# Attention phase: the store of the last score tiles to DRAM moves from the sync queue to the scalar queue, and the sync slot is reordered around it

A Trainium2 kernel in raw Bass, reviewed for correctness before it was run.

## The reference

~~~python
import numpy as np
import jax
import jax.numpy as jnp
def _softmax(x, axis=-1):
    return jax.nn.softmax(x, axis=axis)
def _gelu(x):
    return jax.nn.gelu(x, approximate=True)
def _silu(x):
    return jax.nn.silu(x)
def _sigmoid(x):
    return jax.nn.sigmoid(x)
def _layernorm(x, axis=-1, eps=1e-05):
    m = jnp.mean(x, axis=axis, keepdims=True)
    v = jnp.var(x, axis=axis, keepdims=True)
    return (x - m) / jnp.sqrt(v + eps)
def _scatter_add(tgt, idx, src, axis=0):
    return tgt.at[idx].add(src)
def _segment_sum(src, seg, n):
    return jax.ops.segment_sum(src, seg, n)
kernel_name = 'mk_macaron_d1_jaxref_r4_e87e2b'
def setup_inputs(seed: int=0):
    np.random.seed(seed)
    _w = jnp.asarray
    def _L0_attn_setup():
        import jax, jax.numpy as jnp
        import numpy as np
        B, S, E = (2, 1024, 256)
        H, DQK, DV = (16, 64, 64)
        ROPE_BASE = 10000.0
        def _rope(t):
            D = t.shape[-1]
            inv_freq = 1.0 / ROPE_BASE ** (jnp.arange(0, D, 2, dtype=jnp.float32) / D)
            pos = jnp.arange(t.shape[2], dtype=jnp.float32)
            ang = pos[:, None] * inv_freq[None, :]
            cos = jnp.cos(ang)[None, None]
            sin = jnp.sin(ang)[None, None]
            t1, t2 = (t[..., :D // 2], t[..., D // 2:])
            return jnp.concatenate([t1 * cos - t2 * sin, t1 * sin + t2 * cos], axis=-1)
        key = jax.random.key(seed)
        ks = jax.random.split(key, 4)
        sE = 1.0 / np.sqrt(E)
        sV = 1.0 / np.sqrt(H * DV)
        return {'x': jax.random.normal(ks[0], (B, S, E), jnp.float32), 'Wq': jax.random.normal(ks[1], (E, H * DQK), jnp.float32) * sE, 'bq': jnp.zeros((H * DQK,), jnp.float32), 'Wkv': jax.random.normal(ks[2], (E, H * (DQK + DV)), jnp.float32) * sE, 'bkv': jnp.zeros((H * (DQK + DV),), jnp.float32), 'Wo': jax.random.normal(ks[3], (H * DV, E), jnp.float32) * sV, 'bo': jnp.zeros((E,), jnp.float32)}
    _L0_attn_in = _L0_attn_setup()
    def _L0_ffn_setup():
        import jax, jax.numpy as jnp
        import numpy as np
        B, L, D = (4, 512, 256)
        H = 16
        E = 16
        NS = 16
        S = NS // E
        F = 1024
        EPS = 1e-05
        def _layernorm(x, g, b):
            mu = jnp.mean(x, axis=-1, keepdims=True)
            var = jnp.mean(jnp.square(x - mu), axis=-1, keepdims=True)
            return (x - mu) * jax.lax.rsqrt(var + EPS) * g + b
        def _mha(q, k, v, Wq, bq, Wk, bk, Wv, bv, Wo, bo):
            Bq, Lq, Dm = q.shape
            dh = Dm // H
            qh = (q @ Wq + bq).reshape(Bq, Lq, H, dh)
            kh = (k @ Wk + bk).reshape(Bq, -1, H, dh)
            vh = (v @ Wv + bv).reshape(Bq, -1, H, dh)
            scores = jnp.einsum('bqhd,bkhd->bhqk', qh, kh) / jnp.asarray(np.sqrt(dh), q.dtype)
            attn = jax.nn.softmax(scores, axis=-1)
            out = jnp.einsum('bhqk,bkhd->bqhd', attn, vh).reshape(Bq, Lq, Dm)
            return out @ Wo + bo
        key = jax.random.key(seed)
        ks = jax.random.split(key, 32)
        s = 0.02
        d = {}
        d['x'] = jax.random.normal(ks[0], (B, L, D), jnp.float32)
        d['slot_query'] = jax.random.normal(ks[1], (1, NS, D), jnp.float32) * 0.01
        for i, nm in enumerate(['d_Wq', 'd_Wk', 'd_Wv', 'd_Wo']):
            d[nm] = jax.random.normal(ks[2 + i], (D, D), jnp.float32) * s
        for nm in ['d_bq', 'd_bk', 'd_bv', 'd_bo']:
            d[nm] = jnp.zeros((D,), jnp.float32)
        for i, nm in enumerate(['c_Wq', 'c_Wk', 'c_Wv', 'c_Wo']):
            d[nm] = jax.random.normal(ks[6 + i], (D, D), jnp.float32) * s
        for nm in ['c_bq', 'c_bk', 'c_bv', 'c_bo']:
            d[nm] = jnp.zeros((D,), jnp.float32)
        d['e_ln_g'] = jnp.ones((E, D), jnp.float32)
        d['e_ln_b'] = jnp.zeros((E, D), jnp.float32)
        d['e_W1'] = jax.random.normal(ks[10], (E, D, F), jnp.float32) * s
        d['e_b1'] = jnp.zeros((E, F), jnp.float32)
        d['e_Wg'] = jax.random.normal(ks[11], (E, D, F), jnp.float32) * s
        d['e_bg'] = jnp.zeros((E, F), jnp.float32)
        d['e_W2'] = jax.random.normal(ks[12], (E, F, D), jnp.float32) * s
        d['e_b2'] = jnp.zeros((E, D), jnp.float32)
        return d
    _L0_ffn_in = _L0_ffn_setup()
    _d = {'L0_attn_x': _L0_attn_in['x'], 'L0_attn_Wq': _L0_attn_in['Wq'], 'L0_attn_bq': _L0_attn_in['bq'], 'L0_attn_Wkv': _L0_attn_in['Wkv'], 'L0_attn_bkv': _L0_attn_in['bkv'], 'L0_attn_Wo': _L0_attn_in['Wo'], 'L0_attn_bo': _L0_attn_in['bo'], 'L0_ffn_slot_query': _L0_ffn_in['slot_query'], 'L0_ffn_d_Wq': _L0_ffn_in['d_Wq'], 'L0_ffn_d_Wk': _L0_ffn_in['d_Wk'], 'L0_ffn_d_Wv': _L0_ffn_in['d_Wv'], 'L0_ffn_d_Wo': _L0_ffn_in['d_Wo'], 'L0_ffn_d_bq': _L0_ffn_in['d_bq'], 'L0_ffn_d_bk': _L0_ffn_in['d_bk'], 'L0_ffn_d_bv': _L0_ffn_in['d_bv'], 'L0_ffn_d_bo': _L0_ffn_in['d_bo'], 'L0_ffn_c_Wq': _L0_ffn_in['c_Wq'], 'L0_ffn_c_Wk': _L0_ffn_in['c_Wk'], 'L0_ffn_c_Wv': _L0_ffn_in['c_Wv'], 'L0_ffn_c_Wo': _L0_ffn_in['c_Wo'], 'L0_ffn_c_bq': _L0_ffn_in['c_bq'], 'L0_ffn_c_bk': _L0_ffn_in['c_bk'], 'L0_ffn_c_bv': _L0_ffn_in['c_bv'], 'L0_ffn_c_bo': _L0_ffn_in['c_bo'], 'L0_ffn_e_ln_g': _L0_ffn_in['e_ln_g'], 'L0_ffn_e_ln_b': _L0_ffn_in['e_ln_b'], 'L0_ffn_e_W1': _L0_ffn_in['e_W1'], 'L0_ffn_e_b1': _L0_ffn_in['e_b1'], 'L0_ffn_e_Wg': _L0_ffn_in['e_Wg'], 'L0_ffn_e_bg': _L0_ffn_in['e_bg'], 'L0_ffn_e_W2': _L0_ffn_in['e_W2'], 'L0_ffn_e_b2': _L0_ffn_in['e_b2']}
    _x0 = _d['L0_attn_x']
    _d['L0_attn_x'] = jax.random.normal(jax.random.fold_in(jax.random.key(seed), 1), (16, 512, 256), dtype=_x0.dtype)
    del _x0
    return _d
def reference(L0_attn_x, L0_attn_Wq, L0_attn_bq, L0_attn_Wkv, L0_attn_bkv, L0_attn_Wo, L0_attn_bo, L0_ffn_slot_query, L0_ffn_d_Wq, L0_ffn_d_Wk, L0_ffn_d_Wv, L0_ffn_d_Wo, L0_ffn_d_bq, L0_ffn_d_bk, L0_ffn_d_bv, L0_ffn_d_bo, L0_ffn_c_Wq, L0_ffn_c_Wk, L0_ffn_c_Wv, L0_ffn_c_Wo, L0_ffn_c_bq, L0_ffn_c_bk, L0_ffn_c_bv, L0_ffn_c_bo, L0_ffn_e_ln_g, L0_ffn_e_ln_b, L0_ffn_e_W1, L0_ffn_e_b1, L0_ffn_e_Wg, L0_ffn_e_bg, L0_ffn_e_W2, L0_ffn_e_b2):
    def _L0_attn_ref(x, Wq, bq, Wkv, bkv, Wo, bo):
        import jax, jax.numpy as jnp
        import numpy as np
        B, S, E = (2, 1024, 256)
        H, DQK, DV = (16, 64, 64)
        ROPE_BASE = 10000.0
        def _rope(t):
            D = t.shape[-1]
            inv_freq = 1.0 / ROPE_BASE ** (jnp.arange(0, D, 2, dtype=jnp.float32) / D)
            pos = jnp.arange(t.shape[2], dtype=jnp.float32)
            ang = pos[:, None] * inv_freq[None, :]
            cos = jnp.cos(ang)[None, None]
            sin = jnp.sin(ang)[None, None]
            t1, t2 = (t[..., :D // 2], t[..., D // 2:])
            return jnp.concatenate([t1 * cos - t2 * sin, t1 * sin + t2 * cos], axis=-1)
        b, s, e = x.shape
        q = x @ Wq + bq
        kv = x @ Wkv + bkv
        k, v = jnp.split(kv, [H * DQK], axis=-1)
        q = _rope(q.reshape(b, s, H, DQK).transpose(0, 2, 1, 3))
        k = _rope(k.reshape(b, s, H, DQK).transpose(0, 2, 1, 3))
        v = v.reshape(b, s, H, DV).transpose(0, 2, 1, 3)
        scores = jnp.einsum('bhqd,bhkd->bhqk', q, k) * (1.0 / np.sqrt(DQK))
        causal = jnp.tril(jnp.ones((s, s), dtype=bool))
        scores = jnp.where(causal[None, None], scores, -jnp.inf)
        probs = jax.nn.softmax(scores, axis=-1)
        out = jnp.einsum('bhqk,bhkd->bhqd', probs, v)
        out = out.transpose(0, 2, 1, 3).reshape(b, s, H * DV)
        return out @ Wo + bo
    def _L0_ffn_ref(x, slot_query, d_Wq, d_Wk, d_Wv, d_Wo, d_bq, d_bk, d_bv, d_bo, c_Wq, c_Wk, c_Wv, c_Wo, c_bq, c_bk, c_bv, c_bo, e_ln_g, e_ln_b, e_W1, e_b1, e_Wg, e_bg, e_W2, e_b2):
        import jax, jax.numpy as jnp
        import numpy as np
        B, L, D = (4, 512, 256)
        H = 16
        E = 16
        NS = 16
        S = NS // E
        F = 1024
        EPS = 1e-05
        def _layernorm(x, g, b):
            mu = jnp.mean(x, axis=-1, keepdims=True)
            var = jnp.mean(jnp.square(x - mu), axis=-1, keepdims=True)
            return (x - mu) * jax.lax.rsqrt(var + EPS) * g + b
        def _mha(q, k, v, Wq, bq, Wk, bk, Wv, bv, Wo, bo):
            Bq, Lq, Dm = q.shape
            dh = Dm // H
            qh = (q @ Wq + bq).reshape(Bq, Lq, H, dh)
            kh = (k @ Wk + bk).reshape(Bq, -1, H, dh)
            vh = (v @ Wv + bv).reshape(Bq, -1, H, dh)
            scores = jnp.einsum('bqhd,bkhd->bhqk', qh, kh) / jnp.asarray(np.sqrt(dh), q.dtype)
            attn = jax.nn.softmax(scores, axis=-1)
            out = jnp.einsum('bhqk,bkhd->bqhd', attn, vh).reshape(Bq, Lq, Dm)
            return out @ Wo + bo
        Bx = x.shape[0]
        q = jnp.broadcast_to(slot_query, (Bx, NS, D))
        o = q + _mha(q, x, x, d_Wq, d_bq, d_Wk, d_bk, d_Wv, d_bv, d_Wo, d_bo)
        os = o.reshape(Bx, E, S, D)
        h = _layernorm(os, e_ln_g[None, :, None, :], e_ln_b[None, :, None, :])
        u = jax.nn.silu(jnp.einsum('besd,edf->besf', h, e_W1) + e_b1[None, :, None, :])
        g = jax.nn.silu(jnp.einsum('besd,edf->besf', h, e_Wg) + e_bg[None, :, None, :])
        y = jnp.einsum('besf,efd->besd', u * g, e_W2) + e_b2[None, :, None, :]
        o = o + y.reshape(Bx, NS, D)
        out = _mha(x, o, o, c_Wq, c_bq, c_Wk, c_bk, c_Wv, c_bv, c_Wo, c_bo)
        return out
    x = L0_attn_x
    x = x + 0.5 * _L0_ffn_ref(_layernorm(x, axis=-1), L0_ffn_slot_query, L0_ffn_d_Wq, L0_ffn_d_Wk, L0_ffn_d_Wv, L0_ffn_d_Wo, L0_ffn_d_bq, L0_ffn_d_bk, L0_ffn_d_bv, L0_ffn_d_bo, L0_ffn_c_Wq, L0_ffn_c_Wk, L0_ffn_c_Wv, L0_ffn_c_Wo, L0_ffn_c_bq, L0_ffn_c_bk, L0_ffn_c_bv, L0_ffn_c_bo, L0_ffn_e_ln_g, L0_ffn_e_ln_b, L0_ffn_e_W1, L0_ffn_e_b1, L0_ffn_e_Wg, L0_ffn_e_bg, L0_ffn_e_W2, L0_ffn_e_b2)
    x = x + _L0_attn_ref(_layernorm(x, axis=-1), L0_attn_Wq, L0_attn_bq, L0_attn_Wkv, L0_attn_bkv, L0_attn_Wo, L0_attn_bo)
    x = x + 0.5 * _L0_ffn_ref(_layernorm(x, axis=-1), L0_ffn_slot_query, L0_ffn_d_Wq, L0_ffn_d_Wk, L0_ffn_d_Wv, L0_ffn_d_Wo, L0_ffn_d_bq, L0_ffn_d_bk, L0_ffn_d_bv, L0_ffn_d_bo, L0_ffn_c_Wq, L0_ffn_c_Wk, L0_ffn_c_Wv, L0_ffn_c_Wo, L0_ffn_c_bq, L0_ffn_c_bk, L0_ffn_c_bv, L0_ffn_c_bo, L0_ffn_e_ln_g, L0_ffn_e_ln_b, L0_ffn_e_W1, L0_ffn_e_b1, L0_ffn_e_Wg, L0_ffn_e_bg, L0_ffn_e_W2, L0_ffn_e_b2)
    return x
_drawn_inputs = setup_inputs
def setup_inputs(seed=0):
    import zlib
    import numpy as np
    out = dict(_drawn_inputs(seed))
    spreads = {'L0_attn_bq': (0.0, 0.59),
     'L0_attn_bkv': (0.0, 0.1),
     'L0_attn_bo': (0.0, 0.1),
     'L0_ffn_d_bq': (0.0, 0.8),
     'L0_ffn_d_bk': (0.0, 0.8),
     'L0_ffn_d_bv': (0.0, 0.8),
     'L0_ffn_d_bo': (0.0, 0.72),
     'L0_ffn_c_bq': (0.0, 0.8),
     'L0_ffn_c_bk': (0.0, 0.8),
     'L0_ffn_c_bv': (0.0, 0.1),
     'L0_ffn_c_bo': (0.0, 0.1),
     'L0_ffn_e_ln_g': (1.0, 0.6),
     'L0_ffn_e_ln_b': (0.0, 0.8),
     'L0_ffn_e_b1': (0.0, 0.8),
     'L0_ffn_e_bg': (0.0, 0.8),
     'L0_ffn_e_b2': (0.0, 0.8)}
    factors = {'L0_ffn_slot_query': 8.0,
     'L0_ffn_d_Wq': 8.0,
     'L0_ffn_d_Wk': 8.0,
     'L0_ffn_d_Wv': 8.0,
     'L0_ffn_d_Wo': 8.0,
     'L0_ffn_c_Wq': 8.0,
     'L0_ffn_c_Wk': 8.0,
     'L0_ffn_c_Wv': 4.481,
     'L0_ffn_e_W1': 8.0,
     'L0_ffn_e_Wg': 8.0,
     'L0_ffn_e_W2': 8.0}
    for name, (base, spread) in spreads.items():
        noise = np.random.default_rng([zlib.crc32(name.encode()), seed]).standard_normal(out[name].shape)
        drawn = base * np.exp(spread * noise) if base else spread * noise
        out[name] = jnp.asarray(drawn.astype(out[name].dtype))
    for name, factor in factors.items():
        out[name] = (out[name] * factor).astype(out[name].dtype)
    return out
~~~

## The kernel before

This version passed the check below.

Parts that the change does not touch are left out, as marked.

~~~python
from contextlib import ExitStack
import numpy as np
import concourse.bass as bass
from concourse import mybir
F32 = mybir.dt.float32
F32R = mybir.dt.float32r
BF16 = mybir.dt.bfloat16
ALU = mybir.AluOpType
ACT = mybir.ActivationFunctionType
AX = mybir.AxisListType
P = 128
B, S, D = 16, 512, 256
TT = S // P
DC = D // P
FH, FDH = 16, 16
NS = 16
HS = FH * NS
HPC = P // FDH
NE, F = 16, 1024
FK = F // P
AH, ADH = 16, 64
AW = AH * ADH
PAIRS = AH // 2
QUAD = 32
EPS = 1e-5
MASKED = -3.0e38
# ... lines 27 to 38 left out
class Setup:
    QUERIES_MM, MATRIX_MM, TURN_MM = 1, 2, 3
    QUERIES, BLOCKS, MATRIX, TURNED = DC, 2 * DC, 2 * DC + 2, 2 * DC + 3
# ... lines 42 to 153 left out
def dispatch_phase(nc, io, g, sem, f, x_dram, xt_dram, xt_out, at_all, ring, x_ready, x0, xt0):
# ... lines 155 to 161 left out
    xt_mm, xt_s = c("xt_mm", DC), c("xt", DC, DC)
    score_mm, max_s, bias_s, exp_s, recip_s, p_s = (
        c("score_mm", DC, DC), c("max", DC), c("bias", DC), c("exp", DC, DC), c("recip", 1), c("p", DC))
    pt_mm, pt_s, at_mm, at_s = c("pt_mm", 2, 4), c("pt", 2, 2), c("at_mm", 1, NB), c("at", 1, 2)
    with ExitStack() as s:
        sb = lambda nm, sh: s.enter_context(nc.sbuf_tensor(name(nm), sh, F32))
        pb = lambda nm, sh: s.enter_context(nc.psum_tensor(name(nm), sh, F32))
# ... lines 169 to 219 left out
        def _(dve):
# ... lines 221 to 239 left out
            def scale(v):
                dve.wait_ge(exp_s.sem, exp_s.at(v.u, DC))
                nc.vector.reciprocal(rinv[:], sums[:]).then_inc(recip_s.sem, 1)
                dve.wait_ge(recip_s.sem, recip_s.at(v.u, 1))
# ... lines 244 to 289 left out
        def _(pe):
# ... lines 291 to 301 left out
            def scores(v):
                pe.wait_ge(xt_s.sem, xt_s.at(v.u, DC))
                pe.wait_ge(exp_s.sem, exp_s.at(v.u, 0))
                for m in range(DC):
                    for c in range(DC):
# ... lines 307 to 349 left out
        def _(act):
            for at, credit in ((xt_s, DC), (exp_s, DC), (pt_s, 2)):
                act.sem_inc(at.sem, credit)
            def copy_x(v):
# ... lines 354 to 359 left out
            def exps(v, m):
                act.wait_ge(pt_mm.sem, pt_mm.at(v.u, -2))
                act.wait_ge(bias_s.sem, bias_s.at(v.u, m + 1))
                nc.scalar.activation(prob[:, v.par, m, :], ps_s[:, m, :], ACT.Exp, bias=ebias[:, m:m + 1],
                                     accum_out=sums[:, m:m + 1]).then_inc(exp_s.sem, 1)
            def copy_p(v):
                act.wait_ge(at_mm.sem, at_mm.at(v.u, 0))
# ... lines 367 to 385 left out
def expert_phase(nc, io, g, sem, f, at_all, kT, vT, ring, x_dram, xt_dram, x0, xt0):
    name = lambda x: f"ex{f}_{x}"
    one = lambda x: sem(f"ex_{x}")
    NP, UP, DOWN = NE // 2, ExpertRing.UP, ExpertRing.DOWN
# ... lines 390 to 396 left out
    with ExitStack() as s:
        sb = lambda nm, sh: s.enter_context(nc.sbuf_tensor(name(nm), sh, F32))
        pb = lambda nm, sh: s.enter_context(nc.psum_tensor(name(nm), sh, F32))
# ... lines 400 to 665 left out
class Ahead:
    NAMES, QUARTER = "qkvo", 512
# ... lines 668 to 747 left out
COMBINE_X, COMBINE_T = 4, 2
def combine_loads(sem):
    return [sem(f"com_x_in{i}") for i in range(COMBINE_X)], [sem(f"com_xt_in{i}") for i in range(COMBINE_T)]
def combine_phase(nc, io, g, sem, f, x_dram, xt_dram, out_dram, kT, vT, x0, xt0):
# ... lines 752 to 754 left out
    W, NB, RX, RT = 2, 4, COMBINE_X, COMBINE_T
# ... lines 756 to 759 left out
    u_mm, u_s, q_mm, q_s = c("u_mm", 1, 1), c("u", 1, 1), c("q_mm", DC), c("q", DC, DC)
    s_mm, max_s, sub_s, exp_s, sum_s, rec_s, p_s = (
        c(x, 2, credit) for x, credit in (("s_mm", 2), ("max", 0), ("sub", 2), ("exp", 0), ("sum", 0), ("rec", 0), ("p", 0)))
    pt_mm, pt_s, o_mm, o_s = c("pt_mm", 2, 2), c("pt", 2, 1), c("o_mm", 2, 1), c("o", 2, 2)
    unit = lambda k, i: Unit(NB, k, i)
    with ExitStack() as s:
        sb = lambda nm, sh: s.enter_context(nc.sbuf_tensor(name(nm), sh, F32))
        pb = lambda nm, sh: s.enter_context(nc.psum_tensor(name(nm), sh, F32))
# ... lines 768 to 830 left out
        def _(dve):
# ... lines 832 to 840 left out
            def scale(v, h):
                dve.wait_ge(exp_s.sem, exp_s.at(v.u, h + 1))
                pr = heads(prob[:, h])
                nc.vector.tensor_reduce(sm[:], pr, AX.X, ALU.add).then_inc(sum_s.sem, 1)
# ... lines 845 to 982 left out
        def _(act):
# ... lines 984 to 992 left out
            def exps(v, h):
                act.wait_ge(sub_s.sem, sub_s.at(v.u, h + 1))
                act.wait_ge(pt_mm.sem, pt_mm.at(v.u, h - 1))
                nc.scalar.activation(prob[:, h], s1[:, h], ACT.Exp).then_inc(exp_s.sem, 1)
            def copy_p(v, h):
                act.wait_ge(pt_mm.sem, pt_mm.at(v.u, h + 1))
# ... lines 999 to 1020 left out
def attention_phase(nc, io, g, sem, x_dram, out_dram, r_dram, last_dram, x_ready, ffn_sems, next_in, xin, xres, spare):
    NP = PAIRS
    NEAR, QB = TT - 2, P // QUAD
    FAR = {TT - 1: 0, TT - 2: TT}
    NF = 2 * TT - 1
    WIDTH = [NEAR * P - kb * P for kb in range(NEAR)]
    OFF = {}
    TURNS = [[(hh, kb) for hh in range(2)] for kb in range(NEAR)]
# ... lines 1029 to 1035 left out
    FULL = sum(WIDTH)
    XRES, BIAS, X_LOAD, X_STATS, X_MOMENTS, X_NORM, X_TURN = 7, 0, 0, 1, 3, 4, 5
    OUT0, LEAD, AHEAD = 4, 4, 7
    WIDE, SPLIT, MIDDLE = range(3)
    MAX_AT = (3, 4, 3, 1)
# ... lines 1041 to 1048 left out
    swap_s = [c(f"swap{i}", 32 * NP) for i in range(2)]
    s_mm, mask_s, max_s, exp_s = c("s_mm", 4 * NP), c("mask", 3 * NP), c("max", 4 * NP), c("exp", 8 * NP)
    inv_s, row_s, spread_s = c("inv", 2 * NP), c("row", 16 * NP), c("spread", 32 * NP)
    pt_mm, pta_s, pv_mm = c("pt_mm", NEAR * NP), c("pta", NEAR * NP), c("pv_mm", NP)
    put_s, got_s, turn_s = c("put", 16 * NP), c("got", 64 * NP), c("turn", NP)
    on_s, ohi_s, olo_s = c("on", NP), c("ohi", NP), c("olo", NP)
    v_mm, v_s, wo_mm, xb_s, xo_s = c("v_mm", NP), c("v", NP), c("wo_mm", NP, 1), c("xb", TT), c("xo", NP, 1)
    PLACE = [slice(o, o + (qt + 1) * P) for qt, o in enumerate((0, P))]
    def need(eng, cnt, j, value):
        if isinstance(j, int) and j * cnt.per + value + cnt.credit <= 0:
            return
        eng.wait_ge(cnt.sem, cnt.at(j, value))
    def need_held(eng, cnt, j, value):
        if isinstance(j, int) and j * cnt.per + value + cnt.credit <= 0:
            return
        hold(g, eng, cnt.sem, cnt.at(j, value))
    class Slot:
        def __init__(self, j, p, first, last):
            self.j, self.p, self.first, self.last = j, p, first, last
            self.at = p % NP
        def has(self, q):
            return (q >= 0 or not self.first) and (q < NP or not self.last)
        def values(self):
            if self.at == X_TURN:
                return [u for u in (self.p + 1, self.p + 2) if self.has(u)]
            if self.at == X_TURN + 1:
                return []
            return [self.p + 1] if self.has(self.p + 1) else []
        def output(self):
            return self.p >= OUT0 or not self.first
    def program(eng, slot):
        for p in range(-2, LEAD):
            slot(Slot(0, p, True, False))
        with eng.Fori(0, (B - 2) // AHEAD) as k:
            for i in range(AHEAD):
                for p in range(LEAD, NP):
                    slot(Slot(k * AHEAD + i, p, False, False))
                for p in range(LEAD):
                    slot(Slot(k * AHEAD + (i + 1), p, False, False))
        for p in range(LEAD, NP):
            slot(Slot(B - 2, p, False, False))
        for p in range(NP + LEAD):
            slot(Slot(B - 1, p, False, True))
    with ExitStack() as s:
        sb = lambda nm, sh, dt=F32: s.enter_context(nc.sbuf_tensor(n(nm), sh, dt))
        pb = lambda nm, sh: s.enter_context(nc.psum_tensor(n(nm), sh, F32))
        split = lambda i: [t[:].rearrange("p (c n) -> p c n", c=(PAIRS if i == 3 else DC)) for t in g.wide[2 * i:2 * i + 2]]
        wq, wk, wv, wo = (split(i) for i in range(4))
        cos, sin = g.cos, g.sin
        bqs, bk, bvc = g.bqs, g.bk, sb("bvc", [P, PAIRS])
        bo = sb("bo", [P, D])
        masked = sb("masked", [P, P], BF16)
        acc = sb("acc", [P, TT, D])
        stats, mv, veps, rstd, shift = sb("st", [P, TT, 6]), sb("mv", [P, TT, 2]), sb("ve", [P, TT]), sb("rs", [P, TT]), sb("shift", [P, TT])
        xT = g.xT
        v = sb("v_sb", [P, 2, TT, 2 * P])
        z, zs = sb("z_sb", [P, 2, 2, S]), sb("zs", [P, 2, 2, S])
        qk = [[sb(f"{w}T_{x}", [P, 2, S], F32R) for x in ("hi", "lo")] for w in "qk"]
        prob, far = sb("prob", [P, 2, 2, FULL]), sb("far", [P, 2, QB, 2, NF, QUAD])
        got, farT = sb("got", [P, QB, 2 * NF, QUAD]), sb("farT", [P, 2 * NF, P])
        nmax, sums = sb("nmax", [P, 2, TT, 2]), sb("sums", [P, 2, 2, TT])
        rsum, rsumT = sb("rsum", [P, QUAD]), sb("rsumT", [P, QUAD])
        probT = sb("probT", [P, 2 * FULL])
        R = sb("R", [P, 2, P // QUAD, TT, QUAD])
        oT = [sb(f"oT_{x}", [P, 2, 2, S], F32R) for x in ("hi", "lo")]
        ps_w, ps_x, ps_m = pb("ps_w", [P, 2, S]), pb("ps_x", [P, 2, S]), pb("ps_m", [P, 2, S // 2])
        ps_z = [pb(f"ps_z{i}", [P, S]) for i in range(2)]
        mix_bank = pb("ps_p", [P, S])
        scores_of = lambda qt: (ps_x[:, :, 0:P], ps_m[:], ps_x[:, :, P:S], ps_w[:])[qt]
        v_bank = lambda u: ps_z[1 if u % NP == X_TURN + 2 else 0]
        near = (probT[:, 0:START[1]], spare)
        out_bank = lambda w: mix_bank if (w + OUT0) % NP == X_TURN else ps_z[1]
        raw_wo = far[:].rearrange("p m b h a c -> p (m b h a c)")[:, 0:2048].rearrange("p (c n) -> p c n", c=PAIRS)
        of_head = lambda hh: slice(hh * ADH, (hh + 1) * ADH)
        block = s.enter_context(nc.Block())
        def products(ps, lhs, rhs):
            terms = [(a, b, ch) for a, b in ((0, 0), (0, 1), (1, 0)) for ch in range(len(lhs[0]))]
            for i, (a, b, ch) in enumerate(terms):
                last = nc.tensor.matmul(ps, lhs[a][ch], rhs[b][ch], start=(i == 0), stop=(i == len(terms) - 1))
            return last
        @block.sync
        def _(sp):
            tiles = lambda dram, j: dram[j].rearrange("(i p) d -> p i d", p=P)
            for dst, src in ((masked[:], io["masked"]), (bo[:], io["a_bo"])):
                sp.dma_start(dst, src).then_inc(tab_in, 16)
            sp.dma_start(raw_wo, io["a_Wo"].rearrange("(c p) n -> p c n", p=P)).then_inc(tab_in, 16)
            sp.dma_start(bvc[:], io["a_bv"][0].rearrange("(q p) -> p q", p=P), allow_slow_non_contiguous=True).then_inc(tab_in, 16)
            for h, value in x_ready:
                sp.wait_ge(h, value)
            def swap(j, u):
                for part in z_s:
                    need_held(sp, part, j, u + 1)
                for at in range(0, P, 32):
                    sp.dma_start(zs[at:at + 32, u % 2], z[at ^ 32:(at ^ 32) + 32, u % 2]).then_inc(swap_s[u % 2].sem, 16)
            def rows(j, u):
                need_held(sp, inv_s, j, 2 * u + 2)
                need_held(sp, spread_s, j, 32 * u)
                sp.dma_start(r_dram[u % 2], rsumT[:]).then_inc(row_s.sem, 16)
            def spread(j, u):
                need_held(sp, row_s, j, 16 * (u + 1))
                need_held(sp, on_s, j, u - 1)
                blocks = r_dram[u % 2].rearrange("(b c) r -> b (c r)", c=QUAD)
                for hh in range(2):
                    sp.dma_start(R[of_head(hh), u % 2].rearrange("p b t r -> p b (t r)"),
                                 bcast(blocks[:, hh * P:(hh + 1) * P], 0, ADH)).then_inc(spread_s.sem, 16)
            def put(j, u):
                need_held(sp, exp_s, j, 8 * u + 4)
                need_held(sp, got_s, j, 64 * (u - 1))
                sp.dma_start(last_dram[u % 2], far[:, u % 2].rearrange("p b h a c -> p (b h a c)")).then_inc(put_s.sem, 16)
            def get(j, u):
                need_held(sp, put_s, j, 16 * (u + 1))
                need_held(sp, turn_s, j, u)
                blocks = last_dram[u % 2].rearrange("(t r) (k n) -> k r t n", r=QUAD, k=QB)
                for kb in range(QB):
                    sp.dma_start(got[kb * QUAD:(kb + 1) * QUAD].rearrange("r t a c -> r t (a c)"), blocks[kb]).then_inc(got_s.sem, 16)
            def slot(t):
                j, p = t.j, t.p
                if t.has(p + 2):
                    swap(j, p + 2)
                if t.has(p - 1):
                    rows(j, p - 1)
                    get(j, p - 1)
                if t.has(p):
                    put(j, p)
                if t.has(p - 1):
                    spread(j, p - 1)
                if t.first and p == 0:
                    sp.dma_start(xres[:], tiles(x_dram, j)).then_inc(xres_in.sem, 16)
                if p == XRES:
                    need_held(sp, xo_s, j, 2)
                    if t.last:
                        need_held(sp, out_s, 1, 16)
                        sp.dma_start(xres[:], tiles(out_dram, 1)).then_inc(next_in, 16)
                    else:
                        sp.dma_start(xres[:], tiles(x_dram, j + 1)).then_inc(xres_in.sem, 16)
                if p == X_LOAD:
                    need_held(sp, xt_mm, j, DC)
                    if t.last:
                        need_held(sp, out_s, 0, 16)
                    sp.dma_start(xin[:], tiles(out_dram, 0) if t.last else tiles(x_dram, j + 1)).then_inc(x_in.sem, 16)
                if t.first and p == BIAS + 1:
                    for h in ffn_sems:
                        sp.sem_clear(h)
                if p == OUT0 - 1 and not t.first:
                    need_held(sp, xo_s, j, 0)
                    sp.dma_start(tiles(out_dram, j - 1), acc[:]).then_inc(out_s.sem, 16)
                if p == NP + OUT0 - 1:
                    need_held(sp, xo_s, j, NP)
                    sp.dma_start(tiles(out_dram, j), acc[:]).then_inc(out_s.sem, 16)
            program(sp, slot)
        @block.gpsimd
        def _(pool):
            def rotate(j, u, i):
                m = u % 2
                if i == 1:
                    pool.wait_ge(swap_s[m].sem, swap_s[m].at(j, 64 * (u // 2 + 1)))
                nc.gpsimd.tensor_tensor(z[:, m, i, :], z[:, m, i, :], cos[:], ALU.mult)
                nc.gpsimd.tensor_tensor(zs[:, m, i, :], zs[:, m, i, :], sin[:], ALU.mult).then_inc(sin_s[i].sem, 1)
                pool.wait_ge(sin_s[i].sem, sin_s[i].at(j, u + 1))
                nc.gpsimd.tensor_tensor(z[:, m, i, :], z[:, m, i, :], zs[:, m, i, :], ALU.add).then_inc(sum_s[i].sem, 1)
            def key_low(j, u):
                pool.wait_ge(hi_s[1].sem, hi_s[1].at(j, u + 1))
                hi, lo = qk[1]
                nc.gpsimd.tensor_tensor(lo[:, u % 2, :], z[:, u % 2, 1, :], hi[:, u % 2, :].bitcast(F32), ALU.subtract)\
                    .then_inc(lo_s[1].sem, 1)
            def residual(j, i):
                pool.wait_ge(xres_in.sem, xres_in.at(j, 16))
                nc.gpsimd.tensor_tensor(xres[:, i, :], xres[:, i, :], bo[:], ALU.add).then_inc(xb_s.sem, 1)
            def slot(t):
                j, p = t.j, t.p
                if t.has(p + 1):
                    rotate(j, p + 1, 1)
                    if p == X_NORM:
                        layernorm_rstd(nc, g, pool, mv, veps, rstd, TT, mom_s, veps_s, rstd_s, j + 1)
                    if t.first and p == -1:
                        pool.sem_inc(sin_s[0].sem, 1)
                        pool.wait_ge(sum_s[0].sem, 1)
                    else:
                        rotate(j, p + 1, 0)
                    key_low(j, p + 1)
                if t.first and p == BIAS:
                    pool.wait_ge(bo_s, 1)
                if p in (BIAS + 1, BIAS + 2):
                    for i in range(2):
                        residual(j, 2 * (p - BIAS - 1) + i)
            pool.wait_ge(rope_in, 16 * 16)
            program(pool, slot)
        @block.vector
        def _(dve):
            dve.sem_inc(xo_s.sem, 1)
            def statistics(j, tiles):
                dve.wait_ge(x_in.sem, x_in.at(j, 16))
                for i in tiles:
                    nc.vector.bn_stats(stats[:, i, :], xin[:, i, :]).then_inc(stats_s.sem, 1)
            def moments(j):
                hold(g, dve, stats_s.sem, stats_s.at(j, TT))
                for i in range(TT):
                    nc.vector.bn_aggr(mv[:, i, :], stats[:, i, :]).then_inc(mom_s.sem, 1)
            def recentre(j):
                dve.wait_ge(rstd_s.sem, rstd_s.at(j, 1))
                nc.vector.scalar_tensor_tensor(shift[:], mv[:, :, 0], -1.0, rstd[:], ALU.mult, ALU.mult).then_inc(stats_s.sem, 1)
            def x_low(j):
                for ch in range(DC):
                    dve.wait_ge(xhi_s.sem, xhi_s.at(j, ch + 1))
                    nc.vector.tensor_tensor(xT[1][:, ch, :], ps_z[ch][:], xT[0][:, ch, :].bitcast(F32), ALU.subtract)\
                        .then_inc(xlo_s.sem, 1)
            def result(j, w):
                grp, half = w // 2, w % 2
                t = slice(2 * half, 2 * half + 2)
                dve.wait_ge(wo_mm.sem, wo_mm.at(j, w + 1))
                if grp % 4 == 0:
                    dve.wait_ge(xb_s.sem, xb_s.at(j, TT * (w // NP + 1)))
                    dve.wait_ge(out_s.sem, out_s.at(j, 16 * (w // NP)))
                src = xres if grp % 4 == 0 else acc
                nc.vector.tensor_tensor(acc[:, t, :], out_bank(w)[:].rearrange("p (t d) -> p t d", t=2), src[:, t, :], ALU.add)\
                    .then_inc(xo_s.sem, 1)
            def query_low(j, u):
# ... lines 1266 to 1287 left out
            def reciprocals(j, p):
                dve.wait_ge(exp_s.sem, exp_s.at(j, 8 * p + 8))
                nc.vector.reciprocal(rsum[:, 0:2 * TT], sums[:, p % 2].rearrange("p h t -> p (h t)")).then_inc(inv_s.sem, 1)
                dve.wait_ge(inv_s.sem, inv_s.at(j, 2 * p + 1))
                need(dve, row_s, j, 16 * p)
                nc.vector.transpose(rsumT[:], rsum[:]).then_inc(inv_s.sem, 1)
            def turn(j, p):
                dve.wait_ge(got_s.sem, got_s.at(j, 64 * (p + 1)))
                need(dve, pv_mm, j, p)
                nc.vector.transpose(farT[:].rearrange("p a (t r) -> p t a r", r=QUAD), got[:]).then_inc(turn_s.sem, 1)
            def divide(j, p):
                dve.wait_ge(pv_mm.sem, pv_mm.at(j, p + 1))
                dve.wait_ge(spread_s.sem, spread_s.at(j, 32 * (p + 1)))
                by_block = mix_bank[:].rearrange("p (t b r) -> p t b r", t=TT, r=QUAD)
                nc.vector.tensor_tensor(by_block, by_block, R[:, p % 2].rearrange("p b t r -> p t b r"), ALU.mult).then_inc(on_s.sem, 1)
            def low_part(j, p):
                dve.wait_ge(ohi_s.sem, ohi_s.at(j, p + 1))
                at = (p // 2) % 2, p % 2
                nc.vector.tensor_tensor(oT[1][:, at[0], at[1], :], mix_bank[:], oT[0][:, at[0], at[1], :].bitcast(F32), ALU.subtract)\
                    .then_inc(olo_s.sem, 1)
            def slot(t):
                j, p = t.j, t.p
                turning = p == X_TURN and not t.last
                if t.has(p):
                    largest(j, p, WIDE)
                if t.has(p - 1):
                    reciprocals(j, p - 1)
                if t.has(p):
                    largest(j, p, SPLIT)
                if t.has(p - 2):
                    divide(j, p - 2)
                if t.has(p):
                    largest(j, p, MIDDLE)
                if t.first and p == -1:
                    first_queries()
                    output_bias()
                early = p == X_TURN + 1 and not t.first
                if early:
                    result(j, p - OUT0)
                if t.has(p + 1):
                    query_low(j, p + 1)
                if p == X_TURN and t.has(p - 2):
                    low_part(j, p - 2)
                if turning:
                    x_low(j + 1)
                if t.output() and not early:
                    result(j, p - OUT0)
                if p != X_TURN and t.has(p - 2):
                    low_part(j, p - 2)
                if p in (X_STATS, X_STATS + 1):
                    statistics(j + 1, range(2 * (p - X_STATS), 2 * (p - X_STATS) + 2))
                if p == X_MOMENTS:
                    moments(j + 1)
                if p == X_NORM:
                    recentre(j + 1)
                if t.has(p - 1):
                    turn(j, p - 1)
            nc.vector.memset(rsum[:], 0.0).then_inc(cos_s, 1)
            dve.wait_ge(tab_in, 16 * 4)
            dve.wait_ge(rope_in, 16 * 16)
            program(dve, slot)
        @block.scalar
        def _(act):
            act.sem_inc(out_s.sem, 16)
            def x_high(j, ch):
                act.wait_ge(xt_mm.sem, xt_mm.at(j, ch + 1))
                nc.scalar.copy(xT[0][:, ch, :], ps_z[ch][:]).then_inc(xhi_s.sem, 1)
            def normalise(j, tiles):
                act.wait_ge(stats_s.sem, stats_s.at(j, TT + 1))
                for i in tiles:
                    nc.scalar.activation(xin[:, i, :], xin[:, i, :], ACT.Identity, bias=shift[:, i:i + 1], scale=rstd[:, i:i + 1]).then_inc(xn_s.sem, 1)
            def evacuate(j, u, i):
                act.wait_ge(z_mm[i].sem, z_mm[i].at(j, u + 1))
                need(act, lo_s[i], j, u - 1)
                at = u % NP
                nc.scalar.activation(z[:, u % 2, i, :], ps_z[i][:], ACT.Identity, bias=(bqs, bk)[i][:, at:at + 1],
                                     scale=(ADH ** -0.5, 1.0)[i]).then_inc(z_s[i].sem, 1)
            def high(j, u, i):
                act.wait_ge(sum_s[i].sem, sum_s[i].at(j, u + 1))
                need(act, s_mm, j, 4 * (u - 1))
                nc.scalar.copy(qk[i][0][:, u % 2, :], z[:, u % 2, i, :]).then_inc(hi_s[i].sem, 1)
            def exps(j, p, qt):
                if qt in FAR:
                    need(act, put_s, j, 16 * (p - 1))
                else:
                    need(act, pt_mm, j, NEAR * (p - 1))
                need(act, inv_s, j, 2 * (p - 1))
                act.wait_ge(max_s.sem, max_s.at(j, 4 * p + MAX_AT[qt]))
                for hh in range(2):
                    src = scores_of(qt)[:, hh, :]
                    if qt not in FAR:
                        dst = prob[:, p % 2, hh, PLACE[qt]]
                    else:
                        dst = far[:, p % 2, :, hh, FAR[qt]:FAR[qt] + qt + 1].rearrange("p b k c -> p k b c")
                        src = src.rearrange("p (k b c) -> p k b c", b=QB, c=QUAD)
                    nc.scalar.activation(dst, src, ACT.Exp,
                                         bias=nmax[:, p % 2, qt, hh:hh + 1],
                                         accum_out=sums[:, p % 2, hh, qt:qt + 1]).then_inc(exp_s.sem, 1)
            def values(j, u):
                ck, half = u // 2, u % 2
                act.wait_ge(v_mm.sem, v_mm.at(j, u + 1))
                need(act, pv_mm, j, 2 * (ck - 2) + 2)
                nc.scalar.copy(v[:, ck % 2, 2 * half:2 * half + 2, :], v_bank(u)[:].rearrange("p (t n) -> p t n", t=2))\
                    .then_inc(v_s.sem, 1)
            def copy_near(j, p):
                need(act, pv_mm, j, p - 1)
                act.wait_ge(pt_mm.sem, pt_mm.at(j, NEAR * p + 1))
                nc.scalar.copy(near[p % 2], ps_z[1][:]).then_inc(pta_s.sem, 1)
            def copy_next(j, p):
                need(act, pv_mm, j, p)
                act.wait_ge(pt_mm.sem, pt_mm.at(j, NEAR * p + 2))
                nc.scalar.copy(probT[:, START[1]:START[2]], ps_z[1][:, 0:START[2] - START[1]]).then_inc(pta_s.sem, 1)
            def high_part(j, p):
                act.wait_ge(on_s.sem, on_s.at(j, p + 1))
                need(act, wo_mm, j, 2 * (p // 2) - 2)
                nc.scalar.copy(oT[0][:, (p // 2) % 2, p % 2, :], mix_bank[:]).then_inc(ohi_s.sem, 1)
            def slot(t):
                j, p = t.j, t.p
                turning, norm = p == X_TURN, p == X_NORM
                if t.has(p + 2):
                    evacuate(j, p + 2, 0)
                    evacuate(j, p + 2, 1)
                if t.has(p + 1):
                    high(j, p + 1, 1)
                if turning:
                    normalise(j + 1, (2,))
                if t.has(p - 1):
                    copy_near(j, p - 1)
                if t.has(p):
                    exps(j, p, 3)
                if turning:
                    normalise(j + 1, (3,))
                if t.has(p + 1):
                    high(j, p + 1, 0)
                if t.has(p - 1):
                    copy_next(j, p - 1)
                if t.has(p):
                    exps(j, p, 2)
                if t.has(p - 2):
                    high_part(j, p - 2)
                for u in t.values()[0:1]:
                    values(j, u)
                for u in t.values()[1:]:
                    values(j, u)
                if turning and not t.last:
                    x_high(j + 1, 0)
                    x_high(j + 1, 1)
                if t.has(p):
                    exps(j, p, 1)
                    exps(j, p, 0)
                if norm:
                    normalise(j + 1, (0, 1))
            program(act, slot)
        @block.tensor
        def _(pe):
            pe.sem_inc(wo_mm.sem, 1)
            def transpose_x(j, ch):
                pe.wait_ge(xn_s.sem, xn_s.at(j, TT))
                pe.wait_ge(v_s.sem, v_s.at(j, ch - 1))
                for i in range(TT):
                    last = nc.tensor.transpose(ps_z[ch][:, i * P:(i + 1) * P], xin[:, i, ch * P:(ch + 1) * P], g.ident[:])
                last.then_inc(xt_mm.sem, 1)
            def output_bias():
                pe.wait_ge(tab_in, 16 * 4)
                for q in range(PAIRS):
                    last = nc.tensor.matmul(mix_bank[:, 0:D], bvc[:, q:q + 1].broadcast_to([P, P]), raw_wo[:, q, :],
                                            start=(q == 0), stop=(q == PAIRS - 1))
                last.then_inc(bo_mm, 1)
            def project(t, u, i):
                j, at = t.j, u % NP
                if at == 0:
                    pe.wait_ge(xlo_s.sem, xlo_s.at(j, DC * (u // NP + 1)))
                elif i == 0:
                    if at == 1:
                        need(pe, z_s[0], j, u)
                    else:
                        need(pe, v_s, j, u - 1)
                else:
                    need(pe, xo_s, j, u - 2 - OUT0)
                    if t.first:
                        need(pe, z_s[1], j, u)
                    if t.first or t.p == LEAD:
                        need(pe, pta_s, j, NEAR * (u - 3))
                w = (wq, wk)[i]
                products(ps_z[i][:], [[part[:, ch, at * P:(at + 1) * P] for ch in range(DC)] for part in w],
                         [[part[:, ch, :] for ch in range(DC)] for part in xT]).then_inc(z_mm[i].sem, 1)
            def values(t, u, half):
                ck, side, second = u // 2, u % 2, v_bank(u) is ps_z[1]
                if half == 0:
                    part = z_s[1 if second else 0]
                    pe.wait_ge(part.sem, part.at(t.j, u + (1 if second else 2) if t.has(u + 1) else u + 1))
                    if second:
                        pe.wait_ge(pta_s.sem, pta_s.at(t.j, NEAR * t.p))
                cols = slice((ck % 4) * 2 * P, (ck % 4 + 1) * 2 * P)
                at = slice((2 * side + half) * P, (2 * side + half + 1) * P)
                out = products(v_bank(u)[:, half * 2 * P:(half + 1) * 2 * P], [[part[:, ch, at] for ch in range(DC)] for part in xT],
                               [[part[:, ch, cols] for ch in range(DC)] for part in wv])
                if half == 1:
                    out.then_inc(v_mm.sem, 1)
            def scores(j, p):
                for part in lo_s:
                    pe.wait_ge(part.sem, part.at(j, p + 1))
                q, k = qk
                def product(ps, hh, qt, m, wide):
                    a, b = ((0, 0), (0, 1), (1, 0))[m]
                    return nc.tensor.matmul(ps, q[a][of_head(hh), p % 2, qt * P:(qt + 1) * P], k[b][of_head(hh), p % 2, 0:wide],
                                            start=(m == 0), stop=(m == 2))
                def shared(second):
                    for m in range(3):
                        product(ps_x[:, 1 - second, 0:2 * P], 1 - second, 0, m, 2 * P)
                        last = product(ps_m[:, second, :], second, 1, m, 2 * P)
                    last.then_inc(s_mm.sem, 1)
                need(pe, exp_s, j, 8 * p)
                shared(0)
                for m in range(3):
                    for hh in range(2):
                        last = product(ps_w[:, hh, :], hh, 3, m, S)
                last.then_inc(s_mm.sem, 1)
                pe.wait_ge(s_mm.sem, s_mm.at(j, 4 * p + 1))
                shared(1)
                for m in range(3):
                    for hh in range(2):
                        last = product(ps_x[:, hh, P:S], hh, 2, m, 3 * P)
                last.then_inc(s_mm.sem, 1)
            def transposes(t, k):
                j, p = t.j, t.p - 1
                if k == 0:
                    if not t.has(t.p):
                        pe.wait_ge(exp_s.sem, exp_s.at(j, 8 * t.p))
                    if t.has(p + 3):
                        pe.wait_ge(z_s[1].sem, z_s[1].at(j, p + 4))
# ... lines 1519 to 1594 left out
class ExpertRing:
    UP, DOWN, TABS = 3, 3, 9 + 4
# ... lines 1597 to 1609 left out
def macaron_block(nc, io):
    sems = ExitStack()
    with sems, ExitStack() as s:
        made = {}
        def sem(name):
            if name not in made:
                made[name] = sems.enter_context(nc.semaphore(name))
            return made[name]
        sb = lambda nm, sh: s.enter_context(nc.sbuf_tensor("sh_" + nm, sh, F32))
# ... lines 1619 to 1628 left out
        x1 = nc.dram_tensor("x_after_ffn", (B, S, D), F32, kind="Internal").ap()
        x2 = nc.dram_tensor("x_after_attention", (B, S, D), F32, kind="Internal").ap()
        rows = nc.dram_tensor("inverse_sums", (2, P, QUAD), F32, kind="Internal").ap()
        last = nc.dram_tensor("last_tiles_blocks", (2, P, 2 * (2 * S - P)), F32, kind="Internal").ap()
        xt = nc.dram_tensor("x_normalised_transposed", (B, P, DC * S), F32, kind="Internal").ap()
# ... lines 1634 to 1640 left out
        def ffn(f, src, dst, x_ready):
            xt_out = [sem(f"dis_xt_out{i}") for i in range(2)]
            with ExitStack() as t:
                at_all = t.enter_context(nc.sbuf_tensor(f"ffn{f}_at", [P, DC, HS, B], F32))
                ring = ExpertRing(lambda n, sh: t.enter_context(nc.sbuf_tensor(f"ffn{f}_{n}", sh, F32)), sem)
                dispatch_phase(nc, io, g, sem, f, src, xt, xt_out, at_all, ring, x_ready, x0, tokens)
                expert_phase(nc, io, g, sem, f, at_all, kT, vT, ring, src, xt, x0, xt0)
            if f == 0:
                with ExitStack() as t:
                    own = lambda nm, sh: t.enter_context(nc.sbuf_tensor(f"att_{nm}", sh, F32R))
                    g.wide = [own(f"w{w}_{x}", [P, 2048]) for w in "qkvo" for x in ("hi", "lo")]
                    g.xT = [own(f"xT_{x}", [P, DC, S]) for x in ("hi", "lo")]
                    g.cos, g.sin = (t.enter_context(nc.sbuf_tensor(f"att_{nm}", [P, S], F32)) for nm in ("cos", "sin"))
                    g.bqs, g.bk = (t.enter_context(nc.sbuf_tensor(f"att_{nm}", [P, PAIRS], F32)) for nm in ("bqs", "bk"))
# ... lines 1655 to 1666 left out
def _rotary_tables():
# ... lines 1668 to 1672 left out
    return (np.ascontiguousarray(np.tile(t, (2, 1)).astype(np.float32)) for t in (cos, sin))
def kernel(**inputs):
# ... lines 1675 to 1708 left out
    io = {k: nc.dram_tensor("in_" + k, v.shape, mybir.dt.from_np(v.dtype), kind="ExternalInput").ap() for k, v in arrays.items()}
    io["out"] = nc.dram_tensor("out_x", (B, S, D), F32, kind="ExternalOutput").ap()
# ... lines 1711 to 1714 left out
~~~

## The change

The exponentials of the far tiles go through DRAM so that they can be regrouped into 32-row blocks before the vector engine turns them. The author issues that store (`put`) from the scalar engine, right after the exponentials that produce its data. The sync queue then no longer stalls on `exp_s` in the middle of a slot. With `put` gone, sync fetches the previous pair's blocks (`get`) first and handles the inverse sums (`rows`, `spread`) after that.

~~~diff
--- before.py
+++ after.py
@@ -1150,12 +1150,8 @@
                 blocks = r_dram[u % 2].rearrange("(b c) r -> b (c r)", c=QUAD)
                 for hh in range(2):
                     sp.dma_start(R[of_head(hh), u % 2].rearrange("p b t r -> p b (t r)"),
                                  bcast(blocks[:, hh * P:(hh + 1) * P], 0, ADH)).then_inc(spread_s.sem, 16)
-            def put(j, u):
-                need_held(sp, exp_s, j, 8 * u + 4)
-                need_held(sp, got_s, j, 64 * (u - 1))
-                sp.dma_start(last_dram[u % 2], far[:, u % 2].rearrange("p b h a c -> p (b h a c)")).then_inc(put_s.sem, 16)
             def get(j, u):
                 need_held(sp, put_s, j, 16 * (u + 1))
                 need_held(sp, turn_s, j, u)
                 blocks = last_dram[u % 2].rearrange("(t r) (k n) -> k r t n", r=QUAD, k=QB)
@@ -1165,13 +1161,10 @@
                 j, p = t.j, t.p
                 if t.has(p + 2):
                     swap(j, p + 2)
                 if t.has(p - 1):
+                    get(j, p - 1)
                     rows(j, p - 1)
-                    get(j, p - 1)
-                if t.has(p):
-                    put(j, p)
-                if t.has(p - 1):
                     spread(j, p - 1)
                 if t.first and p == 0:
                     sp.dma_start(xres[:], tiles(x_dram, j)).then_inc(xres_in.sem, 16)
                 if p == XRES:
@@ -1382,8 +1375,12 @@
                         src = src.rearrange("p (k b c) -> p k b c", b=QB, c=QUAD)
                     nc.scalar.activation(dst, src, ACT.Exp,
                                          bias=nmax[:, p % 2, qt, hh:hh + 1],
                                          accum_out=sums[:, p % 2, hh, qt:qt + 1]).then_inc(exp_s.sem, 1)
+            def put(j, u):
+                need_held(act, exp_s, j, 8 * u + 4)
+                need_held(act, got_s, j, 64 * (u - 1))
+                act.dma_start(last_dram[u % 2], far[:, u % 2].rearrange("p b h a c -> p (b h a c)")).then_inc(put_s.sem, 16)
             def values(j, u):
                 ck, half = u // 2, u % 2
                 act.wait_ge(v_mm.sem, v_mm.at(j, u + 1))
                 need(act, pv_mm, j, 2 * (ck - 2) + 2)
@@ -1422,8 +1419,9 @@
                 if t.has(p - 1):
                     copy_next(j, p - 1)
                 if t.has(p):
                     exps(j, p, 2)
+                    put(j, p)
                 if t.has(p - 2):
                     high_part(j, p - 2)
                 for u in t.values()[0:1]:
                     values(j, u)
~~~

## The check

The check is the build for the chip, then a run in the instruction-level simulator with its race detector on. The run must end, and the outputs must be finite and agree with the reference within bounds. The ways it can end:

A. it passes
B. a data race: two accesses to the same memory (SBUF, PSUM or DRAM) that nothing orders, a PSUM bank conflict among them
C. a semaphore race: a wait that different increments can meet, or an increment or clear that is not ordered with a wait and can change what the wait sees
D. deadlock or hang: instructions wait on each other for ever, whether the build finds the cycle, the simulator stops, or the run times out
E. NaN or inf turns up in an output or on the way
F. wrong values: finite, but they differ from the reference by more than the check allows
G. a read of memory that was never written or still holds another tile's data, or an access out of bounds
H. the build refuses the kernel: no space, an operand or instruction that the hardware rules do not allow, or a check of the builder such as low-precision accumulation
I. the chip stops the program with an error

## The review, before the run

Notation: slot p runs `put(p)` on the scalar engine and `get(p-1)`, `rows(p-1)`, `spread(p-1)` on sync.

**Source of the store (`far`).** `exps(j, p, 3)` and `exps(j, p, 2)` each add 2 to `exp_s`, so `need_held(act, exp_s, j, 8 * u + 4)` is met exactly when both far tiles are written. Scalar program order places them before `put`. Safe.

**DRAM buffer `last_dram[u % 2]`.** `put(u)` overwrites what `get(u-2)` read. `need_held(act, got_s, j, 64 * (u - 1))` requires gets 0..u-2 to be complete, at four DMAs of 16 each. Safe.

**`got` and `got_s`.** `get(u)` waits for `turn_s` at u. `turn(u-1)` itself waited for `got_s` at 64u, so consecutive gets never overlap. Safe.

**`rows` and `spread`.** `rows(u)` waits for `spread_s` at 32u, and `spread(u)` waits for `row_s` at 16(u+1). Their relative order is unchanged, so one set is in flight at a time. Safe.

**Deadlock.** `get(p-1)` needs `put(p-1)` from scalar slot p-1 and `turn(p-2)` from the end of vector slot p-1. `put(p)` needs `get(p-2)` from sync slot p-1. Moving `get` ahead of `rows` adds no backward edge, since `get(p-1)` needs nothing from `rows(p-1)`. The first and last slots are guarded by `t.has(p)`, and non-positive waits are skipped. No cycle found.

**`put_s`, the place deserving the least trust.** It is one semaphore for all puts, 16 per put. Its waits are `put_s` at 16(u+1) in `get(u)` on sync, and 16(p-1) in `exps` on scalar, which guards reuse of `far[:, p % 2]`.

In the old code sync ran `get(j, p - 1)` before `put(j, p)`. That `get` waited for `put_s` at 16p, so `put(p-1)` had fully landed before `put(p)` was issued. Program order on one queue kept a single put in flight.

After the move that order is gone. Before `put(p)`, the scalar engine knows only these things about earlier puts:
- `exps(p, 3)` and `exps(p, 2)` wait for `put_s` at 16(p-1), which is meant to cover puts 0..p-2.
- `got_s` at 64(p-1) covers gets 0..p-2, and through their waits is again meant to cover puts 0..p-2.

Indirect paths do not help:
- `max_s` for pair p comes from vector slot p. The turn before it is `turn(p-2)`.
- `turn(p-1)` follows `low_part(p-2)`, which needs `high_part(p-2)`, and that stands after `put(p)` on the scalar engine.
- `sum_s` for p+1 depends on `swap(p+1)`, issued in sync slot p-1 before `get(p-1)`.
- `copy_next(p-1)` asks for `pv_mm` at p-1, so it reaches only `turn(p-2)`.

With numbers: `put(0)` adds 16 when it lands. `put(1)` has no positive wait on `put_s` or `got_s`, since both values are zero or negative. `get(0)` waits for `put_s` >= 16. Eight engine completions of `put(0)` plus eight of `put(1)` also make 16. `exps(2, 3)` has the same ambiguity for its 16 before it overwrites `far[:, 0]`. The pattern repeats for every pair.

The Trainium skill's page on DMA bandwidth and descriptors says completion is not FIFO per issuing engine. It also says two in-flight DMAs sharing a semaphore can meet a wait before the earlier one has landed. Sharing the scalar queue is therefore no repair. The kernel elsewhere follows this rule: `swap_s` is two semaphores by parity, and `rows` waits for the previous `spread`.

In simulated time, a whole slot separates two puts, so values would probably come out right. A detector that works by ordering should still object to the wait. It might instead report the consequence as an unordered access to `last_dram` or `far`.

**Build and numerics.** A plain same-dtype copy from the scalar queue is legal. Shapes and arithmetic are unchanged. `hold` is not shown, but it is already called with two different engines.

Chances: A 0.14, B 0.07, C 0.72, D 0.03, E 0.005, F 0.01, G 0.005, H 0.015, I 0.005.

Forecast: C.

## The result

The version failed with a semaphore race.

~~~text
SemaphoreRace: Activation (I-12478) increments semaphore 244:att_put from 16 to 32 and is not ordered after SP (I-4530)'s wait for it >= 16, which can be met by Activation (I-12445) (incremented it to 16) and also by this update: on hardware the wait may pass after either.
~~~

## The repair

A later version passed the same check. Against the failing version:

~~~diff
--- before.py
+++ after.py
@@ -1044,19 +1044,20 @@
     tab_in, rope_in, bo_mm, bo_s, cos_s = (one(x) for x in ("tab", "rope_in", "bo_mm", "bo", "cos"))
     x_in, xres_in, out_s = c("x_in", 16), c("xres_in", 16), c("out", 16, 16)
     stats_s, mom_s, veps_s, rstd_s, xn_s = c("stats", TT + 1, -1), c("moments", TT), c("veps", 1), c("rstd", 1), c("xn", TT)
     xt_mm, xhi_s, xlo_s = c("xt_mm", DC), c("xhi", DC), c("xlo", DC)
     z_mm, z_s, sin_s, sum_s, hi_s, lo_s = ([c(f"{x}_{w}", NP) for w in "qk"] for x in ("z_mm", "z", "sin", "sum", "hi", "lo"))
     swap_s = [c(f"swap{i}", 32 * NP) for i in range(2)]
     s_mm, mask_s, max_s, exp_s = c("s_mm", 4 * NP), c("mask", 3 * NP), c("max", 4 * NP), c("exp", 8 * NP)
     inv_s, row_s, spread_s = c("inv", 2 * NP), c("row", 16 * NP), c("spread", 32 * NP)
     pt_mm, pta_s, pv_mm = c("pt_mm", NEAR * NP), c("pta", NEAR * NP), c("pv_mm", NP)
-    put_s, got_s, turn_s = c("put", 16 * NP), c("got", 64 * NP), c("turn", NP)
+    put_s = [c(f"put{i}", 8 * NP) for i in range(2)]
+    got_s, turn_s = c("got", 64 * NP), c("turn", NP)
     on_s, ohi_s, olo_s = c("on", NP), c("ohi", NP), c("olo", NP)
     v_mm, v_s, wo_mm, xb_s, xo_s = c("v_mm", NP), c("v", NP), c("wo_mm", NP, 1), c("xb", TT), c("xo", NP, 1)
     PLACE = [slice(o, o + (qt + 1) * P) for qt, o in enumerate((0, P))]
     def need(eng, cnt, j, value):
         if isinstance(j, int) and j * cnt.per + value + cnt.credit <= 0:
             return
         eng.wait_ge(cnt.sem, cnt.at(j, value))
     def need_held(eng, cnt, j, value):
         if isinstance(j, int) and j * cnt.per + value + cnt.credit <= 0:
@@ -1146,19 +1147,19 @@
                 sp.dma_start(r_dram[u % 2], rsumT[:]).then_inc(row_s.sem, 16)
             def spread(j, u):
                 need_held(sp, row_s, j, 16 * (u + 1))
                 need_held(sp, on_s, j, u - 1)
                 blocks = r_dram[u % 2].rearrange("(b c) r -> b (c r)", c=QUAD)
                 for hh in range(2):
                     sp.dma_start(R[of_head(hh), u % 2].rearrange("p b t r -> p b (t r)"),
                                  bcast(blocks[:, hh * P:(hh + 1) * P], 0, ADH)).then_inc(spread_s.sem, 16)
             def get(j, u):
-                need_held(sp, put_s, j, 16 * (u + 1))
+                need_held(sp, put_s[u % 2], j, 16 * (u // 2 + 1))
                 need_held(sp, turn_s, j, u)
                 blocks = last_dram[u % 2].rearrange("(t r) (k n) -> k r t n", r=QUAD, k=QB)
                 for kb in range(QB):
                     sp.dma_start(got[kb * QUAD:(kb + 1) * QUAD].rearrange("r t a c -> r t (a c)"), blocks[kb]).then_inc(got_s.sem, 16)
             def slot(t):
                 j, p = t.j, t.p
                 if t.has(p + 2):
                     swap(j, p + 2)
                 if t.has(p - 1):
@@ -1355,37 +1356,37 @@
                 at = u % NP
                 nc.scalar.activation(z[:, u % 2, i, :], ps_z[i][:], ACT.Identity, bias=(bqs, bk)[i][:, at:at + 1],
                                      scale=(ADH ** -0.5, 1.0)[i]).then_inc(z_s[i].sem, 1)
             def high(j, u, i):
                 act.wait_ge(sum_s[i].sem, sum_s[i].at(j, u + 1))
                 need(act, s_mm, j, 4 * (u - 1))
                 nc.scalar.copy(qk[i][0][:, u % 2, :], z[:, u % 2, i, :]).then_inc(hi_s[i].sem, 1)
             def exps(j, p, qt):
                 if qt in FAR:
-                    need(act, put_s, j, 16 * (p - 1))
+                    need(act, put_s[p % 2], j, 16 * (p // 2))
                 else:
                     need(act, pt_mm, j, NEAR * (p - 1))
                 need(act, inv_s, j, 2 * (p - 1))
                 act.wait_ge(max_s.sem, max_s.at(j, 4 * p + MAX_AT[qt]))
                 for hh in range(2):
                     src = scores_of(qt)[:, hh, :]
                     if qt not in FAR:
                         dst = prob[:, p % 2, hh, PLACE[qt]]
                     else:
                         dst = far[:, p % 2, :, hh, FAR[qt]:FAR[qt] + qt + 1].rearrange("p b k c -> p k b c")
                         src = src.rearrange("p (k b c) -> p k b c", b=QB, c=QUAD)
                     nc.scalar.activation(dst, src, ACT.Exp,
                                          bias=nmax[:, p % 2, qt, hh:hh + 1],
                                          accum_out=sums[:, p % 2, hh, qt:qt + 1]).then_inc(exp_s.sem, 1)
             def put(j, u):
                 need_held(act, exp_s, j, 8 * u + 4)
                 need_held(act, got_s, j, 64 * (u - 1))
-                act.dma_start(last_dram[u % 2], far[:, u % 2].rearrange("p b h a c -> p (b h a c)")).then_inc(put_s.sem, 16)
+                act.dma_start(last_dram[u % 2], far[:, u % 2].rearrange("p b h a c -> p (b h a c)")).then_inc(put_s[u % 2].sem, 16)
             def values(j, u):
                 ck, half = u // 2, u % 2
                 act.wait_ge(v_mm.sem, v_mm.at(j, u + 1))
                 need(act, pv_mm, j, 2 * (ck - 2) + 2)
                 nc.scalar.copy(v[:, ck % 2, 2 * half:2 * half + 2, :], v_bank(u)[:].rearrange("p (t n) -> p t n", t=2))\
                     .then_inc(v_s.sem, 1)
             def copy_near(j, p):
                 need(act, pv_mm, j, p - 1)
                 act.wait_ge(pt_mm.sem, pt_mm.at(j, NEAR * p + 1))
~~~

## Why

**The fault.** `put_s` is one semaphore for all stores into `last_dram`. Every store adds 16 to it: `act.dma_start(last_dram[u % 2], ...).then_inc(put_s.sem, 16)`. On sync, the only wait for it is in `get`: `need_held(sp, put_s, j, 16 * (u + 1))`. That wait is meant to say that `put(u)` has landed. It says so only if `put(u+1)` cannot add anything before `put(u)` has landed.

Before the change one queue gave that order. In slot p, sync ran `get(j, p - 1)` and then `put(j, p)`. The `get` had already waited for 16p on `put_s`, so at most one store was in flight.

The change moves `put` to the scalar engine, after `exps(j, p, 2)`. The scalar engine's waits on earlier stores and loads reach only as far back as pair p-2:
- `need_held(act, got_s, j, 64 * (u - 1))` covers gets 0 to u-2.
- `need(act, put_s, j, 16 * (p - 1))` in `exps` is meant to cover puts 0 to p-2, though `put(p-1)` can help to fill that count as well.

**The numbers in the message.** On the scalar engine, `put` first runs in the slot with p = 0, because `t.has(p)` is false for negative p in the first batch. `put(0)` takes the semaphore from 0 to 16 and `put(1)` takes it from 16 to 32. The wait for 16 on SP is that of `get(0)`.

So I-12445 is `put(0)`, I-12478 is `put(1)`, and I-4530 is the wait of `get(0)`. For u = 1 the scalar engine's `got_s` value is 64 * 0, and `exps` asks `put_s` for 16 * 0. With j = 0 both waits are skipped. Nothing visible places `put(1)` after SP's wait, and the tool confirms that no such path exists.

**The repair.** `put_s = [c(f"put{i}", 8 * NP) for i in range(2)]` gives each parity its own semaphore. With NP = 8, each gets four stores of 16 per batch, or 64, which is `8 * NP`.

`get(u)` now waits for `16 * (u // 2 + 1)` on `put_s[u % 2]`. The next increment of that semaphore comes from `put(u+2)`, which waits for `got_s` at 64(u+1). That value needs all four loads of `get(u)`, and sync issues those after its wait on `put_s`. The ambiguous increment is therefore ordered.

In `exps`, the wait `16 * (p // 2)` covers the same-parity puts up to p-2. The next same-parity store is `put(p)`, later on the same engine. The boundary works too: u = -1 in a later batch gives 16 * 0 plus 64 per earlier batch, which is all of their odd stores.

This is a cure. Two stores may still overlap, but they fill different halves of `last_dram` and count on different semaphores. All the semaphore lines belong together; putting `got_s, turn_s` on a line of their own is only layout. The repair keeps `put` on the scalar engine and `get` ahead of `rows`, and that version passed, so neither is at fault in itself.

**Not settled.** The tool stopped at one wait. Whether it would also have named the scalar engine's wait in `exps(2, 3)` is not run. No run shows whether any value came out wrong.

## On a chip

It can do harm: the Trainium skill's page on DMA bandwidth and descriptors says that completions of two DMAs in flight on one semaphore can together fill a wait before the earlier one has landed, and reports stale reads on trn2 from this. Here `get(0)` could load rows of `last_dram[0]` that `put(0)` has not yet written. Whether the time between two stores makes this rare or absent in this kernel is not shown.

## The review in hindsight

The review forecast C and named the wait and both increments that the tool later reported. The deciding step was to ask what sync program order had given for free ("That `get` waited for `put_s` at 16p, so `put(p-1)` had fully landed before `put(p)` was issued") and then to look for a replacement on the scalar engine. Working u = 1 with numbers showed that both remaining waits were zero or negative.

It also pointed to `swap_s`, split by parity, and the repair has that form.

One search was thinner than it reads. The list of indirect paths does not follow `pt_mm` into the tensor engine, although `copy_near` and `copy_next` wait for it before `put`. Part of the tensor engine's code is left out, so reading alone could not fully close that path. The tool's message does.

## What to carry to other kernels

When a DMA moves from one engine's queue to another, list the orders its old place gave without a wait of its own, above all "the previous transfer was waited for before the next was issued". For each wait on a semaphore shared by successive DMAs, find what keeps the next increment behind that wait, or behind the landing of all the DMAs that the wait counts; if the answer is only another queue's program order, nothing does. With two buffers in flight, use one semaphore per buffer, and check that the next increment of each waits for the consumer of the previous one.
